# A change to a kernel

A Trainium2 kernel in Tile. Each change is traced through the code before it is run; then its result is given, and at the end why.

## The inputs

The reference program's inputs, by name, type and shape:

~~~text
x: float32 [384, 1024]
src: int32 [6528]
dst: int32 [6528]
edge_type_5: int32 [6528]
L0_gnn_edge_type_weights: float32 [4]
L0_gnn_wq: float32 [1024, 1024]
L0_gnn_bq: float32 [1024]
L0_gnn_wk: float32 [1024, 1024]
L0_gnn_bk: float32 [1024]
L0_gnn_wv: float32 [1024, 1024]
L0_gnn_bv: float32 [1024]
L0_gnn_wiq: float32 [1024, 1024]
L0_gnn_biq: float32 [1024]
L0_gnn_wik: float32 [1024, 1024]
L0_gnn_bik: float32 [1024]
L0_gnn_wiv: float32 [1024, 1024]
L0_gnn_biv: float32 [1024]
L0_gnn_wo: float32 [1024, 1024]
L0_gnn_bo: float32 [1024]
~~~

## The kernel

This version passes the check below.

~~~python
import itertools
from contextlib import ExitStack
import concourse.bass as bass
import concourse.tile as tile
from concourse import mybir
from concourse.masks import make_identity
from concourse._compat import with_exitstack
F32 = mybir.dt.float32
F32R = mybir.dt.float32r
I32 = mybir.dt.int32
F16 = mybir.dt.float16
PSC = 32768.0
AF = mybir.ActivationFunctionType
OP = mybir.AluOpType
AX = mybir.AxisListType
N, D, NT, KT, NP = 384, 1024, 3, 8, 8
E = 6528
EC = E // 128
CELLS = N * N
EPS = 1e-5
@with_exitstack
def gnn_kernel(ctx: ExitStack, tc: tile.TileContext, x, edges, erows, etw, wq, wk, wv, wiq, wik, wiv, wo,
               bcol, bo, out):
    nc = tc.nc
    const = ctx.enter_context(tc.tile_pool(name="const", bufs=1))
    big = ctx.enter_context(tc.tile_pool(name="big", bufs=1))
    wpool = ctx.enter_context(tc.tile_pool(name="wpool", bufs=4))
    work = ctx.enter_context(tc.tile_pool(name="work", bufs=2))
    psum = ctx.enter_context(tc.tile_pool(name="psum", bufs=2, space=bass.MemoryType.PSUM))
    dram = ctx.enter_context(tc.tile_pool(name="dram", bufs=1, space=bass.MemoryType.DRAM))
    ctx.enter_context(tc.manual_schedule())
    EB = 6
    NTAB, RNG = 3, EC // 3
    JI = [0, 1, 3, 5, 8, 11, 14, RNG]
    WARM = (20, 6, 0)
    def bank(tag):
        return psum.tile([128, 512], F32, tag=tag, name=tag, bufs={"g": 3, "a": 1}.get(tag, 2))
    def gtile(tag):
        return big.tile([128, 2, KT, N], F32R, tag=tag, name=tag)
    chunks = [("v", m) for m in range(8)] + [("q", m) for m in range(8)]
    chunks += [("iv", k) for k in range(8)] + [("k", m) for m in range(8)]
    for p in range(8):
        chunks += [("iq", p), ("ik", p)]
    chunks += [("o", k) for k in range(8)]
    W = {"v": wv, "q": wq, "k": wk, "iq": wiq, "ik": wik, "iv": wiv, "o": wo}
    raw, whl = {}, {}
    NCH = len(chunks)
    def load(w):
        if w >= NCH:
            return
        n, m = chunks[w]
        raw[w] = wpool.tile([128, D], F32, tag="raw", name="raw", bufs=4)
        nc.sync.dma_start(raw[w], W[n][m])
    def split_hi(w, dst=None, dve=False):
        if w >= NCH:
            return
        if dst is None:
            t = wpool.tile([128, 2, D], F32R, tag="whl", name="whl", bufs=4)
            dst = (t[:, 0, :], t[:, 1, :])
        whl[w] = dst
        if dve:
            nc.vector.tensor_copy(dst[0], raw[w])
        else:
            nc.scalar.activation(dst[0], raw[w], AF.Copy)
    def split_lo(w, eng=None):
        if w < NCH:
            hi, lo = whl[w]
            (eng or nc.vector).tensor_tensor(lo, raw[w], hi.bitcast(F32), OP.subtract)
    def split(w, lo_eng=None, dst=None, hi_dve=False):
        split_hi(w, dst, hi_dve)
        split_lo(w, lo_eng)
    G3 = gtile("g3")
    xall = G3.bitcast(F32).rearrange("p a k n -> p (a k n)")
    xt = [xall[:, t * D:(t + 1) * D] for t in range(NT)]
    xn = [xall[:, (NT + t) * D:(NT + t + 1) * D] for t in range(NT)]
    ert = work.tile([128, N], F32, tag="e", name="er", bufs=EB)
    er = ert[:, :2 * EC].bitcast(I32)
    for t in range(NT):
        nc.sync.dma_start(xt[t], x[t * 128:(t + 1) * 128, :])
    nc.sync.dma_start(er, erows)
    load(0)
    ed = const.tile([128, 3 * EC], I32, name="ed")
    nc.sync.dma_start(ed, edges)
    load(1)
    bc = const.tile([128, 48], F32, name="bc")
    nc.sync.dma_start(bc, bcol)
    ew = const.tile([128, 4], F32, name="ew")
    nc.sync.dma_start(ew, etw.partition_broadcast(128))
    ident = const.tile([128, 128], F32, name="ident")
    make_identity(nc, ident)
    upper = const.tile([128, 128], F32, name="upper")
    epsc = const.tile([128, 1], F32, name="epsc")
    nc.vector.memset(epsc, EPS / 4)
    sq = const.tile([128, 1], F32, name="sq")
    nc.scalar.activation(sq, epsc, AF.Sqrt)
    key = const.tile([128, EC], F32, name="key")
    cnt = const.tile([128, EC], F32, name="cnt")
    val = const.tile([128, EC], F32, name="val")
    idx = const.tile([128, EC], I32, name="idx")
    w8 = const.tile([128, 12], F32, name="w8")
    tmpe = ed.bitcast(F32).rearrange("p (a c) -> p a c", a=3)
    dump = const.tile([128, 1], F32, name="dump")
    tabs = [dram.tile([CELLS + 128, 1], F32, name=f"tab{g}") for g in range(NTAB)]
    ma = const.tile([128, NT, N], F32, name="ma")
    krow = dram.tile([EC, 128], F32, name="krow")
    zero = work.tile([128, N], F32, tag="e", name="zero", bufs=EB)
    mbt = {}
    def mask_consts():
        nc.gpsimd.memset(upper, 1.0)
        nc.gpsimd.affine_select(upper, upper, pattern=[[1, 128]], compare_op=OP.is_gt, fill=0.0, base=0,
                                channel_multiplier=-1)
        nc.gpsimd.iota(dump.bitcast(I32), pattern=[[0, 1]], base=CELLS, channel_multiplier=1)
        nc.gpsimd.tensor_copy(w8[:, 8:9], dump.bitcast(I32))
        nc.gpsimd.memset(zero, 0.0)
    def mask_fill():
        nc.gpsimd.memset(ma, -3.0e38)
        for j in range(NT):
            nc.gpsimd.tensor_scalar(ma[:, j, j * 128:(j + 1) * 128], ident, 3.0e38, -3.0e38, op0=OP.mult, op1=OP.add)
    def table_clear(g):
        nc.sync.dma_start(tabs[g][:CELLS, :].rearrange("(j p m) o -> p j (m o)", p=128, m=N),
                          zero[:, None, :].to_broadcast([128, NT, N]))
    def mask_floats():
        nc.gpsimd.tensor_copy(ed.bitcast(F32), ed)
    def mask_keys():
        nc.gpsimd.tensor_scalar(tmpe[:, 0, :], tmpe[:, 0, :], float(N), None, op0=OP.mult)
        nc.gpsimd.tensor_tensor(key, tmpe[:, 0, :], tmpe[:, 1, :], OP.add)
    def softplus_a():
        nc.vector.tensor_scalar(w8[:, 0:4], ew, 0.0, None, op0=OP.max)
        nc.vector.scalar_tensor_tensor(w8[:, 4:8], ew, -1.0, ew, op0=OP.mult, op1=OP.min)
    def softplus_b():
        nc.scalar.activation(w8[:, 4:8], w8[:, 4:8], AF.Exp)
        nc.scalar.activation(w8[:, 4:8], w8[:, 4:8], AF.Ln, bias=1.0)
        nc.scalar.activation(sq, epsc, AF.Exp)
    def softplus_c():
        nc.vector.tensor_tensor(w8[:, 4:8], w8[:, 4:8], w8[:, 0:4], OP.add)
        nc.vector.tensor_scalar(w8[:, 4:8], w8[:, 4:8], 8.0, 1.0e-37, op0=OP.mult, op1=OP.max)
    def mask_values():
        t, ty = tmpe[:, 0, :], tmpe[:, 2, :]
        nc.gpsimd.tensor_scalar(val, ty, 0.0, w8[:, 7:8], op0=OP.is_equal, op1=OP.mult)
        for i in range(4):
            nc.gpsimd.tensor_scalar(t, ty, float(i + 1), w8[:, 4 + i:5 + i], op0=OP.is_equal, op1=OP.mult)
            nc.gpsimd.tensor_tensor(val, val, t, OP.add)
    krt = work.tile([128, N], F32, tag="e", name="kr", bufs=EB)
    kf = ert[:, :2 * EC]
    def key_rows():
        nc.gpsimd.tensor_copy(kf, er)
        nc.gpsimd.tensor_scalar(kf[:, :EC], kf[:, :EC], float(N), None, op0=OP.mult)
        nc.gpsimd.tensor_tensor(krt[:, :EC], kf[:, :EC], kf[:, EC:], OP.add)
        nc.sync.dma_start(krow.rearrange("c j -> (c j)").rearrange("(p e) -> p e", p=128), krt[:, :EC])
    rows = {}
    PA = 6
    sc_order = [r * RNG + j for j in range(RNG) for r in range(NTAB)]
    def parts(g):
        return [(r * RNG + g * PA, min(r * RNG + (g + 1) * PA, (r + 1) * RNG)) for r in range(NTAB)]
    krv = {}
    def key_load(g, s):
        if s == 0:
            t = work.tile([128, 2, NT, N], F32, tag="pt", name="rows")
            krv[g] = t.rearrange("p a k n -> p (a k n)")
        c0, c1 = parts(g)[s]
        dst = krv[g][:, s * PA * 128:(s * PA + c1 - c0) * 128]
        for c in range(c0, c1):
            rows[c] = krv[g][:, (s * PA + c - c0) * 128:(s * PA + c - c0 + 1) * 128]
        nc.sync.dma_start(dst, krow[c0:c1, :].rearrange("c j -> (c j)").partition_broadcast(128))
    def mask_base():
        for j in range(NT):
            d = work.tile([128, N], F32, tag="e", name="d", bufs=EB)
            nc.gpsimd.tensor_tensor(d[:, :128], ident, w8[:, 7:8].to_broadcast([128, 128]), OP.mult)
            blk = ma[:, j, j * 128:(j + 1) * 128]
            nc.gpsimd.tensor_tensor(blk, blk, d[:, :128], OP.add)
    def mask_detect(c):
        junk = work.tile([128, 128], mybir.dt.bfloat16, tag="junk", name="junk", bufs=2)
        nc.vector.scalar_tensor_tensor(junk, rows[c], key[:, c:c + 1], upper,
                                       op0=OP.is_equal, op1=OP.mult, accum_out=cnt[:, c:c + 1])
    def mask_index(j0, j1):
        k, n, i, t0 = (a.rearrange("p (r j) -> p r j", r=NTAB)[:, :, j0:j1] for a in (key, cnt, idx, tmpe[:, 0, :]))
        nc.vector.scalar_tensor_tensor(t0, n, 2.0 * CELLS, k, op0=OP.mult, op1=OP.add)
        nc.vector.tensor_scalar(i, t0, w8[:, 8:9], None, op0=OP.min)
    def mask_scatter(i):
        c = sc_order[i]
        nc.gpsimd.indirect_dma_start(out=tabs[c // RNG],
                                     out_offset=bass.IndirectOffsetOnAxis(ap=idx[:, c:c + 1], axis=0),
                                     in_=val[:, c:c + 1], in_offset=None)
    def mask_load(g):
        assert nsc[0] == EC
        if g % 2 == 0:
            mbt["t"] = work.tile([128, 2, NT, N], F32, tag="pt", name="mbs")
        mbt[g] = mbt["t"][:, g % 2, :, :]
        nc.gpsimd.dma_start(mbt[g], tabs[g][:CELLS, :].rearrange("(j p m) o -> p j (m o)", p=128, m=N))
    def mask_select(g):
        nc.vector.copy_predicated(ma, mbt[g].bitcast(I32), mbt[g])
    hT = gtile("g1")
    lnt = work.tile([128, N], F32, tag="e", name="lnt", bufs=EB)
    var, negm, root, vq, inv, rstd = (lnt[:, c:c + NT] for c in (4, 8, 12, 16, 20, 24))
    var = lnt[:, 1:2 * NT:2]
    rrow = work.tile([128, 2, N], F32R, tag="qs", name="rrow").bitcast(F32)[:, 0, :]
    def ln_bn(t, h):
        nc.vector.bn_stats(lnt[:, 30 + 12 * t + 6 * h:36 + 12 * t + 6 * h], xt[t][:, h * 512:(h + 1) * 512])
    def ln_mean(t):
        nc.vector.bn_aggr(lnt[:, 2 * t:2 * t + 2],
                          lnt[:, 30 + 12 * t:42 + 12 * t].rearrange("p (a b) -> p a b", a=2))
        if t < 2:
            nc.scalar.mul(negm[:, t:t + 1], lnt[:, 2 * t:2 * t + 1], -1.0)
    def ln_root():
        nc.scalar.activation(root, var, AF.Sqrt, bias=epsc, scale=0.25)
        nc.scalar.activation(vq, var, AF.Identity, bias=epsc, scale=0.25)
    def ln_rstd():
        nc.vector.reciprocal(inv, root)
        nc.vector.tensor_tensor(inv, inv, vq, OP.mult)
        nc.vector.tensor_tensor(root, root, inv, OP.add)
        nc.vector.reciprocal(rstd, root)
    def ln_row():
        ps = bank("t")
        for t in range(NT):
            nc.tensor.transpose(ps[:, t * 128:(t + 1) * 128], rstd[:, t:t + 1].to_broadcast([128, 128]), ident)
        nc.scalar.activation(rrow, ps[:, :N], AF.Copy)
    def ln_sub(t, c0, c1, eng):
        src, dst = xt[t][:, c0:c1], xn[t][:, c0:c1]
        if eng is nc.scalar:
            nc.scalar.activation(dst, src, AF.Identity, bias=negm[:, t:t + 1])
        elif eng is nc.gpsimd:
            nc.gpsimd.tensor_tensor(dst, src, lnt[:, 2 * t:2 * t + 1].to_broadcast([128, c1 - c0]), OP.subtract)
        else:
            nc.vector.tensor_scalar(dst, src, lnt[:, 2 * t:2 * t + 1], None, op0=OP.subtract)
    def ln_transpose(t):
        pss = []
        for half in range(2):
            ps = bank("st"[half] if t < 2 else "ga"[half])
            for j in range(4):
                k = half * 4 + j
                nc.tensor.transpose(ps[:, j * 128:(j + 1) * 128], xn[t][:, k * 128:(k + 1) * 128], ident)
            pss.append(ps)
        return pss
    def ln_hi(t, half, ps, eng=None):
        hi = hT[:, 0, half * 4:half * 4 + 4, t * 128:(t + 1) * 128]
        if eng is None:
            nc.scalar.activation(hi, ps.rearrange("p (k n) -> p k n", k=4), AF.Relu)
        else:
            eng.tensor_scalar(hi, ps.rearrange("p (k n) -> p k n", k=4), 0.0, None, op0=OP.max)
    def ln_lo(t, half, ps):
        hi = hT[:, 0, half * 4:half * 4 + 4, t * 128:(t + 1) * 128]
        lo = hT[:, 1, half * 4:half * 4 + 4, t * 128:(t + 1) * 128]
        nc.vector.scalar_tensor_tensor(lo, ps.rearrange("p (k n) -> p k n", k=4), 0.0, hi.bitcast(F32),
                                       op0=OP.max, op1=OP.subtract)
    def warm(n):
        for i in range(n):
            ps = bank("g")
            nc.tensor.transpose(ps[:, :128], ident, ident)
    mask_consts()
    warm(WARM[0])
    ln_bn(0, 0)
    ln_bn(0, 1)
    ln_mean(0)
    ln_sub(0, 0, 512, nc.scalar)
    ln_sub(0, 512, D, nc.gpsimd)
    p0 = ln_transpose(0)
    warm(WARM[1])
    ln_bn(1, 0)
    ln_bn(1, 1)
    ln_mean(1)
    ln_sub(1, 0, 512, nc.scalar)
    ln_sub(1, 512, D, nc.gpsimd)
    ln_hi(0, 0, p0[0])
    ln_hi(0, 1, p0[1])
    key_rows()
    load(2)
    load(3)
    for s in range(NTAB):
        key_load(0, s)
    ln_bn(2, 0)
    ln_bn(2, 1)
    ln_mean(2)
    ln_sub(2, 0, 512, nc.vector)
    ln_sub(2, 512, D, nc.vector)
    p1 = ln_transpose(1)
    warm(WARM[2])
    ln_hi(1, 0, p1[0])
    ln_hi(1, 1, p1[1])
    p2 = ln_transpose(2)
    t0 = wpool.tile([128, 2, D], F32R, tag="whl", name="whl", bufs=4)
    whl[0] = (t0[:, 0, :], t0[:, 1, :])
    for c in (slice(0, 512), slice(512, D)):
        nc.scalar.activation(t0[:, 0, c], raw[0][:, c], AF.Copy)
    for c in (slice(0, 512), slice(512, D)):
        nc.gpsimd.tensor_tensor(t0[:, 1, c], raw[0][:, c], t0[:, 0, c].bitcast(F32), OP.subtract)
    load(4)
    ln_hi(2, 0, p2[0], nc.vector)
    ln_hi(2, 1, p2[1])
    ln_root()
    ln_lo(0, 0, p0[0])
    ln_lo(1, 0, p1[0])
    ln_lo(2, 0, p2[0])
    ln_lo(0, 1, p0[1])
    ln_lo(1, 1, p1[1])
    ln_lo(2, 1, p2[1])
    ln_rstd()
    softplus_a()
    mask_floats()
    split(1, nc.gpsimd)
    split_hi(2)
    softplus_b()
    mask_keys()
    def mm3(ps, lhi, llo, rhi, rlo, first, last):
        nc.tensor.matmul(ps, lhi, rhi, start=first, stop=False)
        nc.tensor.matmul(ps, lhi, rlo, start=False, stop=False)
        nc.tensor.matmul(ps, llo, rhi, start=False, stop=last)
    def colmm(ps, w, src, k):
        hi, lo = whl[w]
        mm3(ps[:, :N], hi[:, k * 128:(k + 1) * 128], lo[:, k * 128:(k + 1) * 128],
            src[:, 0, k, :], src[:, 1, k, :], k == 0, k == KT - 1)
    def evac(ps, hi, lo, bias):
        nc.scalar.activation(hi, ps[:, :N], AF.Identity, bias=bias)
        nc.vector.scalar_tensor_tensor(lo, ps[:, :N], bias, hi.bitcast(F32), op0=OP.add, op1=OP.subtract)
    def evac_row(ps, hi, lo, bias):
        f = work.tile([128, N], F32, tag="e", name="f", bufs=EB)
        nc.vector.tensor_tensor(f, ps[:, :N], rrow, OP.mult)
        nc.scalar.activation(hi, f, AF.Identity, bias=bias)
        post.append(lambda: nc.vector.scalar_tensor_tensor(lo, f, bias, hi.bitcast(F32), op0=OP.add, op1=OP.subtract))
    w = 0
    pend, post = [], []
    def flush(last=False):
        while pend:
            pend.pop(0)()
        while last and post:
            post.pop(0)()
    def slot_head(w):
        if w > 0:
            split_hi(w + 2)
        if w != 1:
            flush()
        split_lo(w + 2)
        while post:
            post.pop(0)()
        load(w + 5)
    def proj(src, dst, bidx, extra=None):
        nonlocal w
        for m in range(8):
            slot_head(w)
            ps = bank("g")
            if w == 0:
                al = (0, N)
                for a, b, ks, (n0, n1) in ((0, 0, range(KT), (0, 256)), (0, 0, range(KT), (256, N)),
                                           (1, 0, range(4), al), (0, 1, range(4), al), (1, 0, range(4, KT), al),
                                           (0, 1, range(4, KT), al)):
                    for k in ks:
                        nc.tensor.matmul(ps[:, n0:n1], whl[0][a][:, k * 128:(k + 1) * 128], src[:, b, k, n0:n1],
                                         start=(a == b == k == n0 == 0), stop=(b == 1 and k == KT - 1))
            else:
                for k in range(KT):
                    colmm(ps, w, src, k)
                    if w == 1 and k == 3:
                        ln_row()
                        flush()
                    if w == 28 and k == 3:
                        v2_scale()
            pend.append(lambda ps=ps, m=m: evac_row(ps, dst[:, 0, m, :], dst[:, 1, m, :],
                                                bc[:, bidx * 8 + m:bidx * 8 + m + 1]))
            if extra:
                extra(m)
            w += 1
    def extra_v(m):
        detect(m)
    def detect(s):
        if s == 0:
            softplus_c()
            mask_values()
        if s < NTAB:
            table_clear(s)
        if 3 <= s < 6:
            key_load(1, s - 3)
        if 9 <= s < 12:
            key_load(2, s - 9)
        detects((0, 3, 6)[s] if s < 3 else 2)
        if s >= 3:
            scatters(2)
        residual(s - 8)
    res = big.tile([128, NT, D], F32, tag="g5", name="res")
    xb = [res[:, t, :] for t in range(NT)]
    bob = {}
    def residual(k):
        if k == 0:
            t = work.tile([128, 2, 2, N], F32R, tag="ks", name="bot")
            bob["b"] = t.bitcast(F32).rearrange("p a k n -> p (a k n)")[:, 0:D]
            nc.sync.dma_start(bob["b"], bo.partition_broadcast(128))
        if 1 <= k < 4:
            nc.sync.dma_start(xb[k - 1], x[(k - 1) * 128:k * 128, :])
    def residual_add(i):
        y = res[:, i // 2, i % 2 * 512:i % 2 * 512 + 512]
        nc.gpsimd.tensor_tensor(y, y, bob["b"][:, i % 2 * 512:i % 2 * 512 + 512], OP.add)
    nde = [0]
    def detects(n):
        for i in range(nde[0], min(EC, nde[0] + n)):
            mask_detect(sc_order[i])
            if i + 1 == NTAB * JI[1]:
                mask_index(JI.pop(0), JI[0])
            nde[0] = i + 1
    def extra_q(m):
        detect(8 + m)
    nsc = [0]
    def scatters(n):
        for _ in range(n):
            if nsc[0] < EC:
                mask_scatter(nsc[0])
                nsc[0] += 1
    vT = gtile("g2")
    proj(hT, vT, 2, extra_v)
    qT = gtile("g3")
    proj(hT, qT, 0, extra_q)
    vhl = big.tile([128, NT, 2 * NP, 2, 64], F16, tag="g4", name="vhl")
    vmax = const.tile([128, 8], F32, name="vmax")
    vsc = const.tile([128, 4], F32, name="vsc")
    top, up, down = vsc[:, 0:1], vsc[:, 1:2], vsc[:, 2:3]
    accs = [bank("ststag"[i]) for i in range(6)]
    for k in range(8):
        slot_head(w)
        hi, lo = whl[w]
        for t in range(NT):
            for h in range(2):
                mm3(accs[t * 2 + h], vT[:, 0, k, t * 128:(t + 1) * 128], vT[:, 1, k, t * 128:(t + 1) * 128],
                    hi[:, h * 512:(h + 1) * 512], lo[:, h * 512:(h + 1) * 512], k == 0, k == KT - 1)
        detects(2)
        scatters(2)
        if k == 6:
            mask_fill()
            mask_base()
        w += 1
    def v2_early():
        t = work.tile([128, 2, N], F32R, tag="nat", name="tv", bufs=2)
        tv = t.bitcast(F32).rearrange("p a n -> p (a n)")[:, :512]
        nc.scalar.activation(tv, accs[5], AF.Copy)
        accs[5] = tv
    def v2_max(i):
        nc.vector.tensor_reduce(vmax[:, i:i + 1], accs[i], axis=AX.X, op=OP.max, apply_absolute_value=True)
    def v2_top():
        nc.vector.tensor_reduce(top, vmax[:, 0:6], axis=AX.X, op=OP.max)
        nc.vector.tensor_scalar(top, top, 1.0e-30, None, op0=OP.max)
    def v2_scale():
        ps = bank("g")
        nc.tensor.transpose(ps[:, :128], top.to_broadcast([128, 128]), ident)
        nc.vector.tensor_reduce(top, ps[:, :128], axis=AX.X, op=OP.max)
        nc.vector.tensor_scalar(down.bitcast(I32), top.bitcast(I32), 0x7F800000, None, op0=OP.bitwise_and)
        nc.vector.tensor_scalar(down, down, 2.0 ** -14, None, op0=OP.mult)
        nc.vector.reciprocal(up, down)
        nc.vector.tensor_scalar(down, down, 1.0 / PSC, None, op0=OP.mult)
    def v2_evac(i):
        t, h = divmod(i, 2)
        hi, lo = (vhl[:, t, h * 8:h * 8 + 8, s, :] for s in range(2))
        a = accs[i].rearrange("p (a b) -> p a b", a=8)
        nc.scalar.activation(hi, a, AF.Copy, scale=up)
        post.append(lambda: nc.vector.scalar_tensor_tensor(lo, a, up, hi, op0=OP.mult, op1=OP.subtract))
    def extra_k(m):
        if m < 3:
            pend.extend((lambda i=i: v2_max(i)) for i in ((5, 0), (1, 2), (3, 4))[m])
        if m == 0:
            pend.append(v2_early)
        if m == 2:
            pend.append(v2_top)
        if 4 <= m < 7:
            pend.extend((lambda i=i: v2_evac(i)) for i in ((5, 0), (1, 2), (3, 4))[m - 4])
        scatters(2)
        if m >= 5:
            mask_load(m - 5)
        if m >= 2:
            residual_add(m - 2)
    kT = gtile("g2")
    proj(hT, kT, 1, extra_k)
    flush(True)
    ao = gtile("g1")
    stacks = {}
    gps = {}
    def qk_done(w):
        n, p = chunks[w]
        q2 = nc.scalar if p == 0 else nc.sync
        nat = work.tile([128, 2, N], F32R, tag="nat", name="nat", bufs=2)
        evac(gps[w], nat[:, 0, :], nat[:, 1, :], bc[:, (3 if n == "iq" else 4) * 8 + p:(3 if n == "iq" else 4) * 8 + p + 1])
        nf = nat.bitcast(F32)
        if n == "iq":
            qs = work.tile([128, 2, N], F32R, tag="qs", name="qs")
            qf = qs.bitcast(F32)
            nc.sync.dma_start(qf[0:64, 0, :], nf[0:64, 0, :])
            q2.dma_start(qf[64:128, 0, :], nf[0:64, 1, :])
            nc.sync.dma_start(qf[0:64, 1, :], nf[64:128, 1, :])
            q2.dma_start(qf[64:128, 1, :], nf[64:128, 0, :])
            stacks["q", p] = qs
        else:
            ks = work.tile([128, 2, 2, N], F32R, tag="ks", name="ks")
            kf = ks.bitcast(F32)
            for o in range(2):
                for r in range(2):
                    (q2 if r else nc.sync).dma_start(kf[r * 64:(r + 1) * 64, o, :, :], nf[o * 64:(o + 1) * 64, :, :])
            stacks["k", p] = ks
    tasks, later = [], []
    def run_later():
        for f in later[:]:
            f()
        later.clear()
    def run_tasks():
        while tasks:
            tasks.pop(0)()
    def qk_head(w):
        if pendq:
            pendq.pop(0)()
        if 0 < w - W0 < NTAB:
            mask_select(w - W0)
        split_hi(w + 2)
        eng = nc.gpsimd if (w + 2) % 2 == PAR else None
        if eng is None and now[0] >= 0:
            later.append(lambda: split_lo(w + 2))
        else:
            split_lo(w + 2, eng)
        load(w + 5)
        if w == W0:
            mask_select(0)
    def fill_qk():
        nonlocal w
        for p in range(8):
            for n in ("iq", "ik"):
                tasks.append(lambda w=w: qk_head(w))
                if now[0] < 0:
                    run_tasks()
                gps[w] = bank("g")
                src = qT if n == "iq" else kT
                for k in range(KT):
                    colmm(gps[w], w, src, k)
                    yield 3
                pendq.append(lambda w=w: qk_done(w))
                w += 1
        tasks.append(lambda: pendq.pop(0)())
    pendq = []
    W0 = 32
    WO = NCH - 8
    DT = (0,)
    PRE, RATE, RATE_O, RATE_E = 84, 7.9, 8, 8
    WSTEPS = (36, 38, 42, 44, 47, 51)
    PAR, OPOOL, ODVE = 1, (2, 3, 4, 6), (2,)
    otile = {}
    oacc = {}
    KH = 4
    def wo_prep(k):
        dst = None
        if k == 4:
            otile[0] = gtile("g3").rearrange("p a k n -> p (a k n)")
        if 4 <= k < 7:
            g, b = otile[0], (k - 4) * 2048
            dst = (g[:, b:b + 1024], g[:, b + 1024:b + 2048])
        split_hi(WO + k, dst, k in ODVE)
        if k in OPOOL:
            split_lo(WO + k, nc.gpsimd)
        else:
            later.append(lambda: split_lo(WO + k))
        load(WO + k + 3)
    def omm(t, h, k, c=(0, 512)):
        hi, lo = (a[:, h * 512 + c[0]:h * 512 + c[1]] for a in whl[WO + k])
        mm3(oacc[t, h][:, c[0]:c[1]], ao[:, 0, k, t * 128:(t + 1) * 128], ao[:, 1, k, t * 128:(t + 1) * 128],
            hi, lo, k in (0, KH), k in (KH - 1, KT - 1))
    OT = [(0, 0), (0, 1), (1, 0), (1, 1), (2, 0), (2, 1)]
    OREADY = 18
    now = [-1]
    wready = [0, 0] + [99] * 6
    def ysum(a, c=(0, 512)):
        t, h = OT[a]
        y = xb[t][:, h * 512 + c[0]:h * 512 + c[1]]
        nc.vector.tensor_tensor(y, oacc[t, h][:, c[0]:c[1]], y, OP.add)
        return y
    ysums = []
    def flush_y(n=6):
        for _ in range(min(n, len(ysums))):
            ysum(ysums.pop(0))
    def fill_o():
        first = [(a, k) for c in (0, 2) for a in range(3) for k in (c, c + 1)]
        first += [(a, k) for a in range(3, 6) for k in range(KH)]
        for a, k in first:
            while now[0] < wready[k] or now[0] < 6 * k + OREADY:
                yield 0
            if k == 0:
                oacc[OT[a]] = bank("g")
            omm(*OT[a], k)
            if k == KH - 1:
                ysums.append(a)
            yield 4
        bank_step = (0, 0, 0, 49, 50)
        todo = [(a, k) for k in range(KH, 7) for a in (0, 1, 3, 4, 2)]
        while todo:
            ready = [q for q in todo if now[0] >= max(6 * q[1] + OREADY, wready[q[1]], bank_step[q[0]])]
            if not ready:
                yield 0
                continue
            a, k = ready[0]
            todo.remove(ready[0])
            if k == KH:
                oacc[OT[a]] = bank("gggss"[a])
            omm(*OT[a], k)
            yield 4
    st_ps, es, sts, tps, avs, aof = {}, {}, {}, {}, {}, {}
    S = 48
    def do_S(i):
        h, t = divmod(i, 3)
        p, o = divmod(h, 2)
        qs, ks = stacks["q", p], stacks["k", p]
        ps = st_ps[i] = bank("s")
        for s in range(2):
            nc.tensor.matmul(ps[:, :N], qs[:, o, t * 128:(t + 1) * 128], ks[:, o, s, :], start=(s == 0), stop=(s == 1))
    def do_ttr(i):
        t = i % 3
        e = es[i] = work.tile([128, N], F32, tag="e", name="e", bufs=EB)
        s = sts[i] = work.tile([128, 4], F32, tag="s", name="s", bufs=12)
        nc.vector.tensor_tensor_reduce(e, st_ps.pop(i)[:, :N], ma[:, t, :], -0.125, 3.0e38, OP.add, OP.min, s[:, 0:1])
    def do_exp(i):
        s = sts[i]
        nc.scalar.activation(es[i], es[i], AF.Exp, bias=s[:, 0:1], scale=-1.0, accum_out=s[:, 1:2])
    ptv, plv = [], []
    def pt_setup():
        for _ in range(2):
            f = work.tile([128, 2, NT, N], F32, tag="pt", name="pt").rearrange("p a k n -> p (a k n)").bitcast(F16)
            ptv.extend(f[:, j * 6 * N:(j + 1) * 6 * N].rearrange("p (c n) -> p c n", c=6) for j in range(2))
        f = ptv.pop()
        plv.extend(f[:, 2 * j:2 * j + 2, :] for j in range(3))
    def do_norm(i):
        s = sts[i]
        nc.vector.reciprocal(s[:, 2:3], s[:, 1:2])
        if i % 3 in DT:
            nc.vector.tensor_scalar(s[:, 2:3], s[:, 2:3], PSC, None, op0=OP.mult)
        else:
            nc.gpsimd.tensor_tensor(es[i], es[i], s[:, 2:3].to_broadcast([128, N]), OP.mult)
    planes = {}
    def do_high(i):
        planes[i] = plv[i // 3 % 3]
        nc.scalar.activation(planes[i][:, 0, :], es[i], AF.Copy, scale=sts[i][:, 2:3])
    def do_low(i):
        pl = planes[i]
        nc.vector.scalar_tensor_tensor(pl[:, 1, :], es.pop(i), sts[i][:, 2:3], pl[:, 0, :], op0=OP.mult, op1=OP.subtract)
    def do_turn(i):
        h, t = divmod(i, 3)
        nc.sync.dma_start_transpose(ptv[h % 3][:, :, t * 128:(t + 1) * 128],
                                    planes.pop(i).rearrange("p a n -> p (a n)"))
    def turn_mm(i):
        ps = tps[i] = bank("t")
        for k in range(3):
            nc.tensor.transpose(ps[:, k * 128:(k + 1) * 128], es[i][:, k * 128:(k + 1) * 128], ident)
            yield
    def do_pt(i):
        h, t = divmod(i, 3)
        pt = ptv[h % 3]
        hi, lo = (pt[:, s * 3:s * 3 + 3, t * 128:(t + 1) * 128] for s in range(2))
        pv = tps.pop(i)[:, :N].rearrange("p (k n) -> p k n", k=3)
        nc.scalar.activation(hi, pv, AF.Copy, scale=PSC)
        later.append(lambda: nc.vector.scalar_tensor_tensor(lo, pv, PSC, hi, op0=OP.mult, op1=OP.subtract))
    def av_mm(h):
        ps = avs[h] = bank("a")
        for k in range(3):
            for s in range(2):
                nc.tensor.matmul(ps[:, :N], vhl[:, k, h, :, :], ptv[h % 3][:, 3 * s + k, :],
                                 start=(k == 0 and s == 0), stop=(k == 2 and s == 1))
                yield
    def turns_and_av(tiles, heads):
        a, b = ([g(x) for x in xs] for g, xs in ((turn_mm, tiles), (av_mm, heads)))
        a, b = (itertools.chain(*x) for x in (a, b))
        end = object()
        while True:
            x, y = next(a, end), next(b, end)
            if x is end and y is end:
                return
    def do_ao(h):
        p, o = divmod(h, 2)
        if o == 0:
            aof[p] = work.tile([128, N], F32, tag="aof", name="aof")
        tmp = work.tile([128, N], F32, tag="aot", name="aot", bufs=1)
        ps = avs.pop(h)
        m, l = slice(o * 64, o * 64 + 64), slice(64 - o * 64, 128 - o * 64)
        nc.scalar.activation(tmp[m, :], ps[l, :N], AF.Identity, scale=down[l], bias=bc[m, 40 + p:41 + p])
        dst = aof[p][m, :]
        later.append(lambda: nc.vector.scalar_tensor_tensor(dst, ps[m, :N], down[m], tmp[m, :], op0=OP.mult, op1=OP.add))
    def do_aos(h):
        p = h // 2
        nc.scalar.activation(ao[:, 0, p, :], aof[p], AF.Copy)
        nc.gpsimd.tensor_tensor(ao[:, 1, p, :], aof[p], ao[:, 0, p, :].bitcast(F32), OP.subtract)
    gens = [fill_qk(), fill_o()]
    credit = [0.0]
    def fill(n):
        credit[0] += n
        while credit[0] > 0 and gens:
            try:
                c = next(gens[0])
            except StopIteration:
                gens.pop(0)
                continue
            if c == 0:
                credit[0] = 0.0
                return
            credit[0] -= c
    fill(PRE)
    pt_setup()
    wp = 2
    t_at, a_at = {}, {}
    for h in range(16):
        for t in (1, 2):
            t_at.setdefault(3 * h + 7 if h < 15 else 3 * h + 5 + t, []).append(3 * h + t)
        a_at[3 * h + 10 if h < 15 else 3 * h + 9] = h
    for i in range(S + 12):
        now[0] = i
        r = RATE if len(gens) == 2 else RATE_O if i < S else RATE_E
        fill(r / 2)
        if i < S:
            do_S(i)
        fill(r / 2)
        if 0 <= i - 1 < S:
            do_ttr(i - 1)
        run_later()
        if 0 <= i - 4 < S and (i - 4) % 3 in DT:
            do_low(i - 4)
        if 0 <= i - 2 < S:
            do_exp(i - 2)
        if 0 <= i - 3 < S:
            do_norm(i - 3)
            if (i - 3) % 3 in DT:
                do_high(i - 3)
        turns_and_av(t_at.get(i, []), [a_at[i]] if i in a_at else [])
        for x in t_at.get(i - 1, []):
            do_pt(x)
        if i - 1 in a_at:
            do_ao(a_at[i - 1])
        if a_at.get(i - 3, 0) % 2:
            do_aos(a_at[i - 3])
        run_tasks()
        if 0 <= i - 4 < S and (i - 4) % 3 in DT:
            do_turn(i - 4)
        if i in WSTEPS:
            wo_prep(wp)
            wready[wp] = i + 2
            wp += 1
        flush_y()
    while gens:
        now[0] = 999
        fill(999)
    flush_y()
    def finish(a, c=(0, 512)):
        t, h = OT[a]
        y = ysum(a, c)
        nc.sync.dma_start(out[t * 128:(t + 1) * 128, h * 512 + c[0]:h * 512 + c[1]], y)
    for a in range(5):
        omm(*OT[a], 7)
        finish(a)
    for c in ((0, 256), (256, 512)):
        oacc[OT[5]] = bank("t")
        for k in range(KH, 8):
            omm(*OT[5], k, c)
        finish(5, c)
def kernel(x, src, dst, edge_type_5, L0_gnn_edge_type_weights, L0_gnn_wq, L0_gnn_bq, L0_gnn_wk, L0_gnn_bk,
           L0_gnn_wv, L0_gnn_bv, L0_gnn_wiq, L0_gnn_biq, L0_gnn_wik, L0_gnn_bik, L0_gnn_wiv, L0_gnn_biv,
           L0_gnn_wo, L0_gnn_bo):
    import numpy as np
    import concourse.bacc as bacc
    from concourse.bass_utils import run_bass_kernel_spmd
    def rows(w):
        return np.ascontiguousarray(np.asarray(w).reshape(8, 128, 8, 128).transpose(0, 3, 2, 1)).reshape(8, 128, 1024)
    def cols(w):
        return np.ascontiguousarray(np.asarray(w).T).reshape(8, 128, 1024)
    ins = {
        "x": np.asarray(x),
        "edges": np.ascontiguousarray(np.concatenate(
            [np.asarray(a).reshape(EC, 128).T for a in (src, dst, edge_type_5)], axis=1)),
        "erows": np.ascontiguousarray(np.concatenate([np.asarray(a).reshape(128, EC) for a in (src, dst)], axis=1)),
        "etw": np.asarray(L0_gnn_edge_type_weights),
        "wq": rows(L0_gnn_wq), "wk": rows(L0_gnn_wk), "wv": rows(L0_gnn_wv),
        "wiq": rows(L0_gnn_wiq), "wik": rows(L0_gnn_wik),
        "wiv": cols(L0_gnn_wiv), "wo": cols(L0_gnn_wo),
        "bcol": np.ascontiguousarray(np.concatenate(
            [np.asarray(b).reshape(8, 128).T for b in (L0_gnn_bq, L0_gnn_bk, L0_gnn_bv, L0_gnn_biq, L0_gnn_bik, L0_gnn_biv)],
            axis=1)),
        "bo": np.asarray(L0_gnn_bo),
    }
    nc = bacc.Bacc("TRN2", target_bir_lowering=False, num_devices=1)
    arrays, args = {}, []
    for name, a in ins.items():
        arrays[f"in_{name}_dram"] = a
        args.append(nc.dram_tensor(f"in_{name}_dram", a.shape, mybir.dt.from_np(a.dtype), kind="ExternalInput").ap())
    args.append(nc.dram_tensor("out_0_dram", (N, D), F32, kind="ExternalOutput").ap())
    with tile.TileContext(nc) as tc:
        gnn_kernel(tc, *args)
    r = run_bass_kernel_spmd(nc, [arrays], core_ids=[0])
    return r.results[0]["out_0_dram"]
~~~

## The check

Each version is built for the chip and then run in the instruction-level simulator with its race detector on. The run must end, and the outputs must be finite and agree with the reference within bounds. A version can fail by a data race, a semaphore race, a deadlock, NaN or inf, wrong values, a read of memory that it has not written, or a refusal by the build. The simulator fills memory that was never written with NaN and refuses most reads of bytes that still belong to an earlier tile. Tile gives a tile its slot at its first write; tiles of one tag take their slots in the order in which the code first writes them, while other ready work may be reordered; a deadlock over slots is found when the kernel is built.

## Change 1, to the kernel above

~~~diff
--- before.py
+++ after.py
@@ -10,6 +10,8 @@
 I32 = mybir.dt.int32
 F16 = mybir.dt.float16
 PSC = 32768.0
+HSC = 1024.0
+BF16 = mybir.dt.bfloat16
 AF = mybir.ActivationFunctionType
 OP = mybir.AluOpType
 AX = mybir.AxisListType
@@ -37,8 +39,8 @@
         return psum.tile([128, 512], F32, tag=tag, name=tag, bufs={"g": 3, "a": 1}.get(tag, 2))
     def gtile(tag):
         return big.tile([128, 2, KT, N], F32R, tag=tag, name=tag)
-    chunks = [("v", m) for m in range(8)] + [("q", m) for m in range(8)]
-    chunks += [("iv", k) for k in range(8)] + [("k", m) for m in range(8)]
+    chunks = [("v", m) for m in range(8)] + [("iv", k) for k in range(8)]
+    chunks += [("q", m) for m in range(8)] + [("k", m) for m in range(8)]
     for p in range(8):
         chunks += [("iq", p), ("ik", p)]
     chunks += [("o", k) for k in range(8)]
@@ -51,8 +53,37 @@
         n, m = chunks[w]
         raw[w] = wpool.tile([128, D], F32, tag="raw", name="raw", bufs=4)
         nc.sync.dma_start(raw[w], W[n][m])
+    def scaled(w):
+        return w < NCH and chunks[w][0] in ("q", "k")
+    wsc = const.tile([128, 5, 4], F32, name="wsc")
+    wl1, wup, wdown = (wsc[:, c, :] for c in range(3))
+    wl1b, ones = (wsc[:, c, :].bitcast(BF16)[:, 0:4] for c in (3, 4))
+    ones = ones[:, 0:1]
+    def scan(w):
+        if not scaled(w):
+            return
+        c = slice(w % 4, w % 4 + 1)
+        t = wpool.tile([128, 2, D], F32R, tag="whl", name="whl", bufs=4)
+        p = t.bitcast(F16).rearrange("p a n -> p (a n)")
+        whl[w] = (p[:, 0:D], p[:, D:2 * D])
+        junk = t.bitcast(BF16).rearrange("p a n -> p (a n)")[:, 2 * D:3 * D]
+        nc.scalar.activation(junk, raw[w], AF.Abs, accum_out=wl1[:, c])
+        nc.vector.tensor_copy(wl1b[:, c], wl1[:, c])
+    def scan_sum(w):
+        if not scaled(w):
+            return
+        c = slice(w % 4, w % 4 + 1)
+        ps = bank("t")
+        nc.tensor.matmul(ps[:, 0:1], ones.to_broadcast([128, 128]), wl1b[:, c], start=True, stop=True)
+        nc.vector.tensor_scalar(wdown[:, c].bitcast(I32), ps[:, 0:1].bitcast(I32), 0x7F800000, None, op0=OP.bitwise_and)
+        nc.vector.tensor_scalar(wdown[:, c], wdown[:, c], 1.0e-30, 2.0 ** -14, op0=OP.max, op1=OP.mult)
+        nc.vector.reciprocal(wup[:, c], wdown[:, c])
+        nc.vector.tensor_scalar(wdown[:, c], wdown[:, c], 1.0 / HSC, None, op0=OP.mult)
     def split_hi(w, dst=None, dve=False):
         if w >= NCH:
+            return
+        if scaled(w):
+            nc.scalar.activation(whl[w][0], raw[w], AF.Copy, scale=wup[:, w % 4:w % 4 + 1])
             return
         if dst is None:
             t = wpool.tile([128, 2, D], F32R, tag="whl", name="whl", bufs=4)
@@ -63,7 +94,10 @@
         else:
             nc.scalar.activation(dst[0], raw[w], AF.Copy)
     def split_lo(w, eng=None):
-        if w < NCH:
+        if scaled(w):
+            hi, lo = whl[w]
+            nc.vector.scalar_tensor_tensor(lo, raw[w], wup[:, w % 4:w % 4 + 1], hi, op0=OP.mult, op1=OP.subtract)
+        elif w < NCH:
             hi, lo = whl[w]
             (eng or nc.vector).tensor_tensor(lo, raw[w], hi.bitcast(F32), OP.subtract)
     def split(w, lo_eng=None, dst=None, hi_dve=False):
@@ -89,9 +123,9 @@
     ident = const.tile([128, 128], F32, name="ident")
     make_identity(nc, ident)
     upper = const.tile([128, 128], F32, name="upper")
-    epsc = const.tile([128, 1], F32, name="epsc")
+    small = const.tile([128, 4], F32, name="small")
+    epsc, sq, dump = (small[:, c:c + 1] for c in range(3))
     nc.vector.memset(epsc, EPS / 4)
-    sq = const.tile([128, 1], F32, name="sq")
     nc.scalar.activation(sq, epsc, AF.Sqrt)
     key = const.tile([128, EC], F32, name="key")
     cnt = const.tile([128, EC], F32, name="cnt")
@@ -99,7 +133,6 @@
     idx = const.tile([128, EC], I32, name="idx")
     w8 = const.tile([128, 12], F32, name="w8")
     tmpe = ed.bitcast(F32).rearrange("p (a c) -> p a c", a=3)
-    dump = const.tile([128, 1], F32, name="dump")
     tabs = [dram.tile([CELLS + 128, 1], F32, name=f"tab{g}") for g in range(NTAB)]
     ma = const.tile([128, NT, N], F32, name="ma")
     krow = dram.tile([EC, 128], F32, name="krow")
@@ -107,6 +140,7 @@
     mbt = {}
     def mask_consts():
         nc.gpsimd.memset(upper, 1.0)
+        nc.gpsimd.memset(ones, 1.0)
         nc.gpsimd.affine_select(upper, upper, pattern=[[1, 128]], compare_op=OP.is_gt, fill=0.0, base=0,
                                 channel_multiplier=-1)
         nc.gpsimd.iota(dump.bitcast(I32), pattern=[[0, 1]], base=CELLS, channel_multiplier=1)
@@ -316,6 +350,18 @@
         nc.vector.tensor_tensor(f, ps[:, :N], rrow, OP.mult)
         nc.scalar.activation(hi, f, AF.Identity, bias=bias)
         post.append(lambda: nc.vector.scalar_tensor_tensor(lo, f, bias, hi.bitcast(F32), op0=OP.add, op1=OP.subtract))
+    def evac_scaled(ps, hi, lo, bias, c):
+        f = work.tile([128, N], F32, tag="e", name="f", bufs=EB)
+        nc.vector.tensor_scalar(f, ps[:, :N], wdown[:, c:c + 1], bias, op0=OP.mult, op1=OP.add)
+        nc.scalar.activation(hi, f, AF.Copy)
+        post.append(lambda: nc.vector.tensor_tensor(lo, f, hi.bitcast(F32), OP.subtract))
+    def norm_planes(k):
+        f = work.tile([128, N], F32, tag="e", name="f", bufs=EB)
+        hb = hT.bitcast(F32)
+        nc.gpsimd.tensor_tensor(f, hb[:, 0, k, :], hb[:, 1, k, :], OP.add)
+        nc.vector.scalar_tensor_tensor(f, f, HSC, rrow, op0=OP.mult, op1=OP.mult)
+        nc.scalar.activation(h16[:, 0, k, :], f, AF.Copy)
+        post.append(lambda: nc.vector.tensor_tensor(h16[:, 1, k, :], f, h16[:, 0, k, :], OP.subtract))
     w = 0
     pend, post = [], []
     def flush(last=False):
@@ -332,6 +378,7 @@
         while post:
             post.pop(0)()
         load(w + 5)
+        scan(w + 3)
     def proj(src, dst, bidx, extra=None):
         nonlocal w
         for m in range(8):
@@ -351,10 +398,15 @@
                     if w == 1 and k == 3:
                         ln_row()
                         flush()
-                    if w == 28 and k == 3:
+                    if w == 20 and k == 3:
                         v2_scale()
-            pend.append(lambda ps=ps, m=m: evac_row(ps, dst[:, 0, m, :], dst[:, 1, m, :],
-                                                bc[:, bidx * 8 + m:bidx * 8 + m + 1]))
+            scan_sum(w + 3)
+            if scaled(w):
+                pend.append(lambda ps=ps, m=m, w=w: evac_scaled(ps, dst[:, 0, m, :], dst[:, 1, m, :],
+                                                                bc[:, bidx * 8 + m:bidx * 8 + m + 1], w % 4))
+            else:
+                pend.append(lambda ps=ps, m=m: evac_row(ps, dst[:, 0, m, :], dst[:, 1, m, :],
+                                                        bc[:, bidx * 8 + m:bidx * 8 + m + 1]))
             if extra:
                 extra(m)
             w += 1
@@ -394,8 +446,8 @@
             if i + 1 == NTAB * JI[1]:
                 mask_index(JI.pop(0), JI[0])
             nde[0] = i + 1
-    def extra_q(m):
-        detect(8 + m)
+    def extra_iv(k):
+        detect(8 + k)
     nsc = [0]
     def scatters(n):
         for _ in range(n):
@@ -404,8 +456,8 @@
                 nsc[0] += 1
     vT = gtile("g2")
     proj(hT, vT, 2, extra_v)
-    qT = gtile("g3")
-    proj(hT, qT, 0, extra_q)
+    h16 = gtile("g3").bitcast(F16).rearrange("p a k n -> p (a k n)")[:, :2 * KT * N]
+    h16 = h16.rearrange("p (a k n) -> p a k n", a=2, k=KT)
     vhl = big.tile([128, NT, 2 * NP, 2, 64], F16, tag="g4", name="vhl")
     vmax = const.tile([128, 8], F32, name="vmax")
     vsc = const.tile([128, 4], F32, name="vsc")
@@ -418,11 +470,9 @@
             for h in range(2):
                 mm3(accs[t * 2 + h], vT[:, 0, k, t * 128:(t + 1) * 128], vT[:, 1, k, t * 128:(t + 1) * 128],
                     hi[:, h * 512:(h + 1) * 512], lo[:, h * 512:(h + 1) * 512], k == 0, k == KT - 1)
-        detects(2)
-        scatters(2)
-        if k == 6:
-            mask_fill()
-            mask_base()
+        scan_sum(w + 3)
+        norm_planes(k)
+        extra_iv(k)
         w += 1
     def v2_early():
         t = work.tile([128, 2, N], F32R, tag="nat", name="tv", bufs=2)
@@ -448,7 +498,7 @@
         a = accs[i].rearrange("p (a b) -> p a b", a=8)
         nc.scalar.activation(hi, a, AF.Copy, scale=up)
         post.append(lambda: nc.vector.scalar_tensor_tensor(lo, a, up, hi, op0=OP.mult, op1=OP.subtract))
-    def extra_k(m):
+    def extra_q(m):
         if m < 3:
             pend.extend((lambda i=i: v2_max(i)) for i in ((5, 0), (1, 2), (3, 4))[m])
         if m == 0:
@@ -457,15 +507,23 @@
             pend.append(v2_top)
         if 4 <= m < 7:
             pend.extend((lambda i=i: v2_evac(i)) for i in ((5, 0), (1, 2), (3, 4))[m - 4])
+        detects(2)
+        scatters(2)
+        if m == 6:
+            mask_fill()
+            mask_base()
+    def extra_k(m):
         scatters(2)
         if m >= 5:
             mask_load(m - 5)
         if m >= 2:
             residual_add(m - 2)
+    qT = gtile("g1")
+    proj(h16, qT, 0, extra_q)
     kT = gtile("g2")
-    proj(hT, kT, 1, extra_k)
+    proj(h16, kT, 1, extra_k)
     flush(True)
-    ao = gtile("g1")
+    ao = gtile("g3")
     stacks = {}
     gps = {}
     def qk_done(w):
@@ -539,7 +597,7 @@
     def wo_prep(k):
         dst = None
         if k == 4:
-            otile[0] = gtile("g3").rearrange("p a k n -> p (a k n)")
+            otile[0] = gtile("g1").rearrange("p a k n -> p (a k n)")
         if 4 <= k < 7:
             g, b = otile[0], (k - 4) * 2048
             dst = (g[:, b:b + 1024], g[:, b + 1024:b + 2048])
~~~

### Trace

1. The hunks in order.
 - Constants `HSC` and `BF16`.
 - `chunks` reordered: v 0–7, iv 8–15, q 16–23, k 24–31.
 - New `scaled`, tile `wsc`, `scan` (tag "whl") and `scan_sum` (PSUM tag "t").
 - `split_hi`/`split_lo` gain an fp16 branch for q and k.
 - `epsc`, `sq`, `dump` move into `small`; `ones` gets a memset.
 - New `evac_scaled` and `norm_planes` (tag "e", writing `h16`).
 - `slot_head` gains `scan(w + 3)`; `v2_scale` moves to w == 20; `proj` gains `scan_sum(w + 3)`.
 - `extra_iv` takes `detect(8 + k)`; `h16` takes tag "g3".
 - The iv loop gains `scan_sum(w + 3)` and `norm_planes(k)`.
 - The v2 work moves to `extra_q` and the mask loads stay in `extra_k`; `qT` goes to "g1", `ao` to "g3", `otile` to "g1".

2. Chunk numbers against the loops. `proj(hT, vT, 2, extra_v)` runs w = 0..7, the iv loop 8..15, `proj(h16, qT, ...)` 16..23, `proj(h16, kT, ...)` 24..31, and `W0 = 32`. Each loop meets its own weights. These agree.

3. Is the layout in `scan` free of overlap? The whl tile has 2·1024 four-byte elements, 8192 bytes. The fp16 high plane is bytes 0–2047, the low plane 2048–4095. The junk is bf16 elements 2048–3071, bytes 4096–6143. No two meet.

4. Do whl and raw slots suffice with the earlier allocation? At w = 13, `split_hi(15)` writes tile 15 first and `scan(16)` tile 16; live tiles are 13, 14, 15, 16, and 16 takes the slot of 12, whose matmuls stand earlier. At w = 14, `scan(17)` takes the slot of 13. At w = 30, `split_hi(32)` takes the slot of 28. For raw, `load(w + 5)` reuses the slot of w + 1, last read by `split_lo(w + 1)` in head w - 1; `scan(w + 3)` reads a chunk loaded in head w - 2. Four slots of each are enough.

5. Who writes the new small operands? `ones` is filled by `nc.gpsimd.memset(ones, 1.0)` in `mask_consts`. `wl1[:, c]` is the accumulator output of the Abs activation, `wl1b` its bf16 copy, and `wup`, `wdown` come from `scan_sum`. Column w % 4 is reused four chunks later: `scan(20)` runs in head 17 and writes `wl1`, which chunk 16 no longer needs; `scan_sum(20)` rewrites `wdown` column 0 at slot 17, after the `flush()` in head 17 has issued `evac_scaled` for w = 16. The order of the code gives each reader its own value.

6. Are the engines legal? `scan_sum` reads one PSUM tensor on VectorE as int32 and writes SBUF, which the Trainium skill's PSUM page permits. `norm_planes` uses GpSimd on SBUF alone. Matmul operands pair fp16 with fp16 and bf16 with bf16. No illegal operand appears.

7. Buffer turnover. `h16` in "g3" replaces the x planes, finished in the layer norm. `qT` in "g1" replaces `hT`, last read by `norm_planes(7)` at w = 15. `kT` in "g2" replaces `vT`, last read at w = 15. `ao` in "g3" follows `h16`, last read at w = 31. `otile` in "g1" is taken at the fifth output chunk, i = 42 by `WSTEPS` with wp starting at 2 (36→2, 38→3, 42→4); the last `colmm` on `qT` belongs to fill_qk. Its generator starts with PRE = 84 credits and gets about 7.9 a step over 384 credits: about 38 steps. The first write to `otile` therefore follows those reads in code.

8. PSUM tag "t": is there a bank for `scan_sum` inside the iv loop? `bank` gives "g" 3, "a" 1, others 2, which is eight banks. `accs = [bank("ststag"[i]) for i in range(6)]` assigns s, t, s, t, a, g. So `accs[1]` and `accs[3]` take both "t" banks, first written at k = 0 (w = 8).

9. Run the loop. At k = 0..4, w + 3 = 11..15, chunks of iv, and `scan_sum` returns at once. At k = 5, w = 13, `scaled(16)` is true, and `ps = bank("t")` asks for a third "t" tile while both slots hold accumulators that still receive matmuls at k = 6 and 7.

10. When does `accs[1]` let go? Its readers are `v2_max(1)`, queued by `extra_q` at m = 1, and `v2_evac(1)`, queued at m = 5, that is at w = 21 and issued in head 22 (its low half as a post). `accs[3]` is queued at m = 6. Only `accs[5]` is copied out early, by `v2_early`, and it holds a "g" bank. So no "t" bank is released before w = 22.

11. Does the matmul of `scan_sum(16)` stand in front of what frees the slot? On TensorE, it comes before the remaining iv matmuls at k = 6 and 7 into `accs[1]`, which `v2_evac(1)` needs. With the code order that `manual_schedule()` suggests, TensorE waits for a bank whose release needs later TensorE instructions.

12. Could reordering rescue it? `v2_evac(1)` needs `up` from `v2_scale`, which takes `bank("g")` at w = 20. Tiles of one tag are first written in code order, so the "g" tile of w = 16 must be written before it. That tile's matmul needs `whl[16]`, written by `split_hi(16)` with `scale=wup`, and `wup` column 0 comes from `scan_sum(16)`, which waits for "t". The circle is: `scan_sum(16)` → slot of `accs[1]` → `v2_evac(1)` → `v2_scale` → "g" of w = 16 → `split_hi(16)` → `scan_sum(16)`. It closes without any assumption on queue order. Choosing `accs[3]` gives the same circle through `v2_evac(3)`.

13. Weighing. Layout, operands, weights and big buffers close in steps 2–7. The circle over the two "t" banks is certain on every schedule, and a deadlock over slots is found when the kernel is built, before any value is computed. The forecast is a deadlock, first at `scan_sum(16)` in the sixth iv trip.

Verdict before the run: it deadlocks (chance of passing: 3 in 100).

### Result

The version deadlocked.

~~~text
DeadlockException: Deadlock detected!
Tile raw_955 (needed by I-956, InstDMACopy from kernel.py::55) is waiting for a slot of tag 'raw' (without tag= or offset=, a tile's tag is its name) of pool 'wpool' (bufs=4); all of that tag's slots are held by raw_783, raw_823, raw_861, raw_907.
Tile t_884 (needed by I-885, InstMatmult from kernel.py::77) is waiting for a slot of tag 't' (without tag= or offset=, a tile's tag is its name) of pool 'psum' (bufs=2); all of that tag's slots are held by t_648, t_650.
If the tiles on a line above must be live at the same time, raise bufs= for their tag or give some of them another tag.
  line 836, in kernel: with tile.TileContext(nc) as tc:
~~~

## Trying a fix

Steps 8 to 12 found this fault: t_884, needed by I-885 (InstMatmult), is the bank of `scan_sum(16)`, and t_648 and t_650 are `accs[1]` and `accs[3]`. The waiting raw_955 follows from it. `scan_sum` needs a tag with a bank free beside the accumulators; "g" has two.

~~~diff
--- before.py
+++ after.py
@@ -74,5 +74,5 @@
             return
         c = slice(w % 4, w % 4 + 1)
-        ps = bank("t")
+        ps = bank("g")
         nc.tensor.matmul(ps[:, 0:1], ones.to_broadcast([128, 128]), wl1b[:, c], start=True, stop=True)
         nc.vector.tensor_scalar(wdown[:, c].bitcast(I32), ps[:, 0:1].bitcast(I32), 0x7F800000, None, op0=OP.bitwise_and)
~~~

In the iv loop only `accs[5]` holds a "g" bank. At w = 16 it, the projection's tile and `scan_sum(19)` make three; head 17 issues `evac_scaled` and `v2_early`, which free two. At w = 20 the projection, `v2_scale` and `scan_sum(23)` again fit, since each sum is read at once. The PSUM total stays eight banks. What remains is a hidden fault, such as one in the values of the scaled fp16 planes, which no run has reached yet. Chance of passing: 85 in 100.

The patched version passed the check.

The run confirms that `scan_sum` finds its bank under tag "g" and that the values stay within the check's bounds; the patched version was not run on a chip. The patch cures the deadlock and keeps the scaled fp16 planes. It gives up spare "g" banks, since each sum now takes turns with the projections. Giving `accs[1]` or `accs[3]` a "g" bank instead looks possible from the code, untried.

## Why change 1 failed

The rule is Tile's: a tile gets its slot at its first write, and a slot held by an earlier tile comes free only after that tile's last use. An accumulator open across a loop therefore takes its slot out of rotation. Before the change the code asked for no "t" bank between the first iv matmul and the last `v2_evac`, and `v2_scale` took its bank from "g".

On a chip. The build stops while the instructions are being ordered, so no program exists and nothing reaches a chip.

The trace in hindsight. Step 9 decided it, and step 12 closed the circle without leaning on queue order. The raw line of the message leaves step 4's count standing: it is likely the consequence of `split_lo(16)` never running. The pass of the patched version supports the layout, operand and buffer steps 3 to 7 as far as the check goes. No step rested on left-out lines.

To carry over. When a change adds a tile to a tag, count which slots of that tag are held, at the new tile's first write, by tiles that still have uses to come. Then follow whether their release depends on the new tile's own result or on anything else that must come after its first write.
